# A change to a kernel

A Trainium2 kernel in raw Bass. Each change is traced through the code before it is run; then its result is given, and at the end why.

## The inputs

From the reference program:

~~~python
kernel_name = 'mk_conv_attn_hybrid_d4_conv_nhwc256_r4_23a715'
~~~

The reference program's inputs, by name, type and shape:

~~~text
x: float32 [4, 16, 16, 64]
L0_conv_wq: float32 [64, 8]
L0_conv_bq: float32 [8]
L0_conv_wk: float32 [64, 8]
L0_conv_bk: float32 [8]
L0_conv_wv: float32 [64, 64]
L0_conv_bv: float32 [64]
L0_conv_wo: float32 [64, 64]
L0_conv_bo: float32 [64]
L1_conv_wq: float32 [64, 64]
L1_conv_bq: float32 [64]
L1_conv_wk: float32 [64, 64]
L1_conv_bk: float32 [64]
L1_conv_wv: float32 [64, 64]
L1_conv_bv: float32 [64]
L1_conv_rpb: float32 [8, 13, 13]
L2_ffn_Wr: float32 [64, 8]
L2_ffn_br: float32 [8]
L2_ffn_W1: float32 [8, 64, 128]
L2_ffn_b1: float32 [8, 128]
L2_ffn_W2: float32 [8, 128, 64]
L2_ffn_b2: float32 [8, 64]
L2_ffn_gamma: float32 [64]
L2_ffn_beta: float32 [64]
L3_attn_att_w: float32 [192]
L3_attn_z_w: float32 [64, 128]
L3_attn_z_b: float32 [64]
L3_attn_r_w: float32 [64, 128]
L3_attn_r_b: float32 [64]
L3_attn_f_w: float32 [64, 128]
L3_attn_f_b: float32 [64]
L3_ffn_gate_w: float32 [64, 8]
L3_ffn_gate_b: float32 [8]
L3_ffn_w1: float32 [8, 64, 256]
L3_ffn_b1: float32 [8, 256]
L3_ffn_w2: float32 [8, 256, 64]
L3_ffn_b2: float32 [8, 64]
~~~

## The kernel

This version passes the check below. Parts that the changes do not touch are left out, as marked.

~~~python
from contextlib import ExitStack
import numpy as np
import concourse.bass as bass
from concourse import mybir
P = 128
B, HW, C = 4, 16, 64
N = HW * HW
TB = N // P
T = B * TB
C1 = C + 1
D0 = C // 8
NH, HD, WIN = 8, 8, 7
SPAN = (P // HW + WIN // 2) * HW
OFF = (0, N - SPAN)
NT = 9
KS = NT * HD
VW = 32
MASKED = -1e30
WARM = {"start": 9, "weights": 2, "stacks": 8, "b_norm": 12, "logits": 2, "loads": 4, "routing": 10,
# ... lines 20 to 23 left out
QUAD = 4
# ... lines 25 to 28 left out
E3, F3 = 8, 256
CAP3 = -(-B * N * 5 // (4 * E3))
SLOTS = E3 * CAP3
HALF = SLOTS // P // 2
LN_EPS = 1e-5
F32, F32R, BF16, I32, U32 = (mybir.dt.float32, mybir.dt.float32r, mybir.dt.bfloat16,
# ... lines 35 to 37 left out
AX = mybir.AxisListType
def window_start(i):
    return min(max(i - WIN // 2, 0), HW - WIN)
def columns(*pairs):
    at, where = 0, {}
    for name, width in pairs:
# ... lines 44 to 50 stand in the diff
                   ("gate", E3), ("fb2", E3))
def hybrid_kernel(nc, x, xt, w8, w0, wa, w3, w2a, w2b, cst, bias_q, bias_k, lnw, out):
    ctx = ExitStack()
    with ctx:
        def sb(name, shape, dt=F32):
            return ctx.enter_context(nc.sbuf_tensor(name, shape, dt))
        sems = {}
        def sem(name):
            if name not in sems:
# ... lines 60 to 67 stand in the diff
        identb = sb("identb", [P, P], BF16)
        onesb = sb("onesb", [P, P], BF16)
        bias_mem = sb("bias_mem", [P, 2 * NH * TB * SPAN])
        mid_mem = sb("mid_mem", [P, 7232 + (2 * QUAD - 3) * TB * SPAN])
        half_mem = sb("half_mem", [P, 4992])
        stack_mem = sb("stack_mem", [P, B * NH * N])
        taken = {}
        def view(mem, *shape):
            at = taken.get(id(mem), 0)
            size = int(np.prod(shape[1:]))
            taken[id(mem)] = at + size
            v = mem[0:shape[0], at:at + size]
            if len(shape) == 3:
                return v.rearrange("p (a b) -> p a b", a=shape[1])
            return v.rearrange("p (a b c) -> p a b c", a=shape[1], b=shape[2]) if len(shape) == 4 else v
        def view16(mem, *shape):
            at = taken.get(id(mem), 0)
# ... lines 85 to 96 left out
        mhalf = sb("mhalf", [P, T])
        ident = Cs[:, CST["ident"]]
        X = sb("X", [P, T, C])
        VX = sb("VX", [P, T, C1])
        XT = sb("XT", [C1, B * N])
        A0 = sb("A0", [C1, C1])
        Wvo = sb("Wvo", [C1, C])
        G0 = sb("G0", [C1, B * N])
        S_P = sb("S_P", [P, B, TB, N])
        S_PT = sb("S_PT", [P, B, TB, N])
        nmax = sb("nmax", [P, T])
# ... lines 108 to 121 stand in the diff
        QS, KSt = [stack_mem[0:KS, k * words:(k + 1) * words].bitcast(BF16)
                   .rearrange("r (b h n) -> r b h n", b=B, h=NH) for k in range(2)]
        V1 = view(mid_mem, P, T, NH, VW)
        nm1 = sb("nm1", [P, B, NH, TB], BF16)
        diag1 = view16(half_mem, P, 2, NH, TB * P)
        U1 = view(mid_mem, P, 3, TB * SPAN)
        P1 = view(mid_mem, P, 2 * QUAD, TB * SPAN)
        CT1 = view(mid_mem, P, 2, 512)
        rz1 = sb("rz1", [P, 2, TB * 2, 4])
        ctx1 = sb("ctx1", [P, 2, TB * 2, 4, HD])
# ... lines 132 to 134 left out
        LN_STEPS = [("a", TB * b, TB) for b in range(B)] + \
# ... lines 136 to 209 left out
        SB = view(bias_mem, P, T * P)
        ZT = XHL[:, :, :, :].rearrange("p t k c -> p (t k c)")
        y3 = view(mid_mem, P, T, C)
        sat3 = view(mid_mem, P, T, C)
        nan3 = view(mid_mem, P, T, C)
        wild3 = view(mid_mem, P, T, C)
        Y6 = view(mid_mem, P, T, C)
# ... lines 217 to 219 left out
        def normed(engine, s, b):
            half = b // (B // 2)
            if (s, half) in ON_ACT:
                engine.wait_ge(sem("xn_act"), B // 2 * ON_ACT.index((s, half)) + b % (B // 2) + 1)
# ... lines 224 to 252 stand in the diff
            for b in range(0, B, 2):
                sp.wait_ge(sem("y6"), b + 2)
                for k in range(2):
                    sp.dma_start(o_t[b + k], Y6[:, TB * (b + k):TB * (b + k) + TB, :]) \
                        .then_inc(sem("out_stored"), 16)
            sp.wait_ge(sem("out_stored"), 16 * B)
        @block.sync
        def _(sp):
            sp.dma_start(XT[:, :], xt).then_inc(sem("xt_landed"), 16)
            sp.dma_start(Cs[:, :], cst).then_inc(sem("cst_landed"), 16)
            sp.dma_start(X[:, :, :], x.rearrange("b (q p) c -> p (b q) c", p=P)).then_inc(sem("x_landed"), 16)
# ... lines 264 to 277 stand in the diff
            sp.dma_start(W3s[:, :, :], w3).then_inc(sem("w3_landed"), 16)
            sp.dma_start(W2B[:, :, :, :], w2b).then_inc(sem("w2b_landed"), 16)
            final(sp)
        @block.gpsimd
# ... lines 282 to 287 stand in the diff
                pool.memset(tile, value).then_inc(sem("pool_const"), 1)
            pool.wait_ge(sem("cst_landed"), 16)
# ... lines 290 to 309 stand in the diff
                    (mean2[C:C1, :], 1.0), (ones4[:, :], 1.0), (loads1[:, :], float(N))]):
                if k:
                    pool.wait_ge(sem("later_const"), k)
                pool.memset(tile, value).then_inc(sem("later_const"), 1)
            pool.tensor_copy(prefixb[:, :], Cs[:, CST["prefix"]]).then_inc(sem("later_const"), 1)
            def rstd(s, half=0):
# ... lines 316 to 318 left out
                pool.tensor_tensor(ln_rs[s][:, t], ln_ve[s][:, t], mhalf[:, t], ALU.pow).then_inc(sem("ln_rs"), 1)
                if (s, half) in ON_ACT:
                    pool.wait_ge(sem("ln_rs"), n + 1)
                    pool.wait_ge(sem("ln_nm"), ON_ACT.index((s, half)) + 1)
                    pool.tensor_tensor(ln_nb[s][:, t], ln_nm[s][:, t], ln_rs[s][:, t], ALU.mult) \
# ... lines 324 to 353 left out
            pool.tensor_tensor(SD[:, :, :], ident.unsqueeze(1).to_broadcast([P, T, P]),
                               sid[:, :].unsqueeze(2).to_broadcast([P, T, P]), ALU.mult).then_inc(sem("sd"), 1)
            for h in range(2):
                t = slice(h * T // 2, (h + 1) * T // 2)
                pool.wait_ge(sem("y3"), h + 1)
                pool.tensor_tensor(Y6[:, t, :], y3[:, t, :], X5[:, t, :], ALU.add).then_inc(sem("sum3"), 1)
        @block.tensor
        def _(pe):
            def keep_warm(n, idle):
                for _ in range(n):
                    pe.matmul(idle[:, :].rearrange("p (k q) -> p k q", k=4), onesb[:, :],
                              onesb[:, :].unsqueeze(1).to_broadcast([P, 4, P]), start=True, stop=True)
# ... lines 366 to 374 left out
            def scores(b, lhs, rhs):
                for q in range(TB):
                    last = pe.matmul(bank[4 + b % 2][:, q * N:q * N + N], lhs[:, b * N + q * P:b * N + q * P + P],
                                     rhs[:, b * N:b * N + N], start=True, stop=True)
                return last
            def transpose_p(b):
                for k in range(TB):
                    for q in range(TB):
                        last = pe.transpose(bank[6 + b % 2][:, k * N + q * P:k * N + q * P + P],
                                            S_P[:, b, q, k * P:k * P + P], ident)
                return last
            def attend(b, values, width):
                for k in range(TB):
                    last = pe.matmul(bank[2 + b % 2][0:width, 0:N], values[:, TB * b + k, 0:width],
                                     S_PT[:, b, k, :], start=(k == 0), stop=(k == TB - 1))
                return last
            pe.wait_ge(sem("xt_landed"), 16)
            pe.wait_ge(sem("scaled"), 1)
# ... lines 393 to 463 stand in the diff
                    dst = bank[n % 2][:, q * SPAN:q * SPAN + SPAN]
                    pe.matmul(dst, QS[:, b, h, q * P:q * P + P], KSt[:, b, h, OFF[q]:OFF[q] + SPAN],
                              start=True, stop=False)
                    last = pe.matmul(dst, identb[:, :], biasQb[:, h, q * SPAN:q * SPAN + SPAN],
# ... lines 468 to 491 left out
            def attend1(quad):
                b, half = divmod(quad, NH // QUAD)
                pe.wait_ge(sem("p1"), QUAD * (quad + 1))
                if quad == 0:
                    pe.wait_ge(sem("v1"), 1)
# ... lines 497 to 535 left out
            def self_attention_c(lhs, hand_on, warm, middle):
                for i in range(B + 5):
                    keep_warm(warm.get(i, 0), bank[7])
                    if 0 <= i - 2 < B:
# ... lines 540 to 543 left out
                        scores(b, lhs, XF["c"]).then_inc(sem("att_s"), 1)
# ... lines 545 to 556 left out
                    if 0 <= i - 4 < B:
# ... lines 558 to 561 left out
                        attend(b, XN["c"], C1).then_inc(sem("att_ct_p"), 1)
# ... lines 563 to 575 left out
            for i in range(B + 2):
# ... lines 577 to 585 left out
                if 0 <= i - 1 < B:
# ... lines 587 to 592 left out
                    scores(b, XF["a"], XF["a"]).then_inc(sem("a_s"), 1)
# ... lines 594 to 706 left out
            def turn_y(half):
                if half == 0:
                    pe.wait_ge(sem("sb"), 2)
                pe.wait_ge(sem("yt"), E3 // 2 * (half + 1))
# ... lines 711 to 718 left out
                    pe.wait_ge(sem("sb"), 2)
# ... lines 720 to 772 left out
        def _(act):
            act.dma_start(W8[:, :], w8).then_inc(sem("w8_landed"), 16)
            act.dma_start(W0s[:, :], w0).then_inc(sem("w0_landed"), 16)
            act.wait_ge(sem("a0"), 1)
# ... lines 777 to 810 stand in the diff
                    if n >= 2 * QUAD and n % QUAD == 0:
                        act.wait_ge(sem("av1"), n // QUAD - 1)
                    if h in PE_HEADS:
                        act.wait_ge(sem("s1"), n + 1)
                        act.activation(P1[:, n % (2 * QUAD), :], bank[2 + n % 2][:, 0:TB * SPAN], ACT.Exp) \
                            .then_inc(sem("p1"), 1)
                    else:
                        act.wait_ge(sem("u1"), by_dve(n) + 1)
                        act.activation(P1[:, n % (2 * QUAD), :], U1[:, n % 3, :], ACT.Exp).then_inc(sem("p1"), 1)
                m = n - LAG - 1
                if m >= 0 and m % NH == NH - 1:
# ... lines 822 to 825 left out
                    act.activation(CT1[:, b % 2, :], bank[4 + b % 2][:, :], ACT.Copy).then_inc(sem("ct1"), 1)
            def apply_act(s, src, half):
                act.wait_ge(sem("ln_nb"), ON_ACT.index((s, half)) + 1)
                for t in range(half * T // 2, (half + 1) * T // 2):
                    last = act.activation(XN[s][:, t, 0:C], src[:, t, :], ACT.Identity,
                                          bias=ln_nb[s][:, t:t + 1], scale=ln_rs[s][:, t:t + 1])
                    if t % TB == TB - 1:
                        last.then_inc(sem("xn_act"), 1)
            def attention_act_c(nm, dn, ct, width):
                for i in range(B + 6):
# ... lines 836 to 844 left out
                    if 0 <= i - 2 < B:
                        b = i - 2
                        act.wait_ge(sem("att_nm"), b + 1)
                        for q in range(TB):
                            t = TB * b + q
                            act.activation(S_P[:, b, q, :], bank[4 + b % 2][:, q * N:q * N + N], ACT.Exp,
                                           bias=nm[:, t:t + 1], scale=1.0,
# ... lines 852 to 865 left out
            for i in range(B + 1):
# ... lines 867 to 870 left out
                if i >= 1:
                    b = i - 1
                    act.wait_ge(sem("a_s"), b + 1)
                    act.activation(S_PT[:, b, :, :].rearrange("p k q -> p (k q)"), bank[4 + b % 2][:, :], ACT.Exp,
                                   scale=float(C) ** -0.5).then_inc(sem("a_exp"), 1)
# ... lines 876 to 889 left out
            act.wait_ge(sem("pool_const"), 3)
            act.activation(table[:, :], mhalf[0:1, 0:1], ACT.Gelu).then_inc(sem("table"), 1)
# ... lines 892 to 895 left out
            for i in range(0, B * TOPK, TOPK):
                e = act.value_load(slot_e[0:1, i:i + 1], min_val=0, max_val=E2 - 1)
                act.activation(W1sel[:, i, :], WAs[:, bass.ds(e * F2, F2)], ACT.Copy).then_inc(sem("sel_a"), 1)
# ... lines 899 to 909 left out
            for b in range(B):
                act.wait_ge(sem("d_xf_p"), b + 1)
                act.activation(XF["d"][0:C, b * N:b * N + N], bank[b][0:C, 0:N], ACT.Copy).then_inc(sem("d_xf"), 1)
# ... lines 913 to 917 left out
            act.activation(ex3[:, :, :], d3[:, :, :], ACT.Exp).then_inc(sem("ex3"), 1)
            act.wait_ge(sem("sb_p"), 1)
            for h in range(2):
                act.activation(SB[:, h * 512:h * 512 + 512], bank[6 + h][:, :], ACT.Copy).then_inc(sem("sb"), 1)
            act.wait_ge(sem("gathered"), T)
            for c, at, width in ((0, 0, 512), (2, 1024, 256)):
                act.activation(XB[:, at:at + width], bank[c][:, 0:width], ACT.Copy).then_inc(sem("xb"), 1)
# ... lines 925 to 929 left out
            for e in range(E3 + 1):
                if e < E3:
# ... lines 932 to 934 left out
                    act.activation(H3[:, e % 3, 0, :], UP3[0][e % 2][:, 0:CAP3], ACT.Relu,
                                   bias=Cs[:, CST["fb1"]][:, 2 * e:2 * e + 1]).then_inc(sem("h3"), 1)
                if e == 5:
                    y_high(0)
                if e >= 1:
                    f = e - 1
                    act.wait_ge(sem("down3"), f + 1)
                    act.activation(YT[:, f * CAP3:f * CAP3 + CAP3], bank[f % 2][0:C, 0:CAP3], ACT.Identity,
                                   bias=WAs[0:C, WA["fb2"]][:, f:f + 1]).then_inc(sem("yt"), 1)
            y_high(1)
            act.wait_ge(sem("scattered"), SLOTS // P)
            act.activation(ZT[:, 0:512], bank[6][:, :], ACT.Copy).then_inc(sem("zt"), 1)
            for h in range(2):
                t = slice(h * T // 2, (h + 1) * T // 2)
                act.wait_ge(sem("y3"), h + 1)
                act.activation(wild3[:, t, :], y3[:, t, :], ACT.Abs, scale=0.0).then_inc(sem("wild3"), 1)
        @block.vector
        def _(dve):
            steps = [0]
            def counted(ins):
                steps[0] += 1
                ins.then_inc(sem("vector_step"), 1)
                return steps[0]
            def then(ins):
                dve.wait_ge(sem("vector_step"), counted(ins))
            dve.memset(onesb[:, :], 1.0).then_inc(sem("onesb"), 1)
            dve.wait_ge(sem("onesb"), 1)
# ... lines 962 to 1027 stand in the diff
                                  bank[n % 2][:, 0:TB * SPAN].rearrange("p (q k) -> p q k", q=TB),
                                  AX.X, ALU.max, negate=True).then_inc(sem("nm1"), 1)
            def biased(n):
                dve.wait_ge(sem("s1"), n + 1)
                if n == 0:
# ... lines 1033 to 1035 left out
                dve.tensor_tensor(U1[:, n % 3, :], bank[2 + n % 2][:, 0:TB * SPAN], biasK[:, n % NH, :], ALU.add) \
                    .then_inc(sem("u1"), 1)
            def finish1_reciprocal(b):
                dve.wait_ge(sem("turn1"), b + 1)
                v = bank[6][:, :].rearrange("p (j g w) -> p j g w", j=2 * TB, g=4)
                counted(dve.reciprocal(rz1[:, b % 2, :, :], v[:, :, :, HD]))
            def finish1_divide(b):
                v = bank[6][:, :].rearrange("p (j g w) -> p j g w", j=2 * TB, g=4)
                dve.wait_ge(sem("vector_step"), steps[0])
# ... lines 1045 to 1053 left out
            def blocks_of(s, k):
                n = LN_STEPS.index((s, k * T // 2, T // 2) if s != "a" else (s, TB * k, TB))
                first, blocks = LN_STEPS[n][1:]
# ... lines 1057 to 1062 left out
            def aggregate(s, k):
                blocks, n = blocks_of(s, k)
                t = slice(blocks[0], blocks[-1] + 1)
                dve.wait_ge(sem("vector_step"), steps[0])
# ... lines 1067 to 1070 left out
                dve.tensor_scalar(ln_ve[s][:, t], ln_mv[s][:, t, 1], LN_EPS, None, ALU.add).then_inc(sem("ln_ve"), 1)
# ... lines 1072 to 1074 left out
            def stats(s, src, ready, count, k):
# ... lines 1076 to 1111 left out
            def maxima_c(b):
                dve.wait_ge(sem("att_s"), b + 1)
                t = slice(TB * b, TB * b + TB)
                rows = bank[4 + b % 2][:, :].rearrange("p (q k) -> p q k", q=TB)
                dve.tensor_reduce(nmaxc[:, t], rows, AX.X, ALU.max, negate=True).then_inc(sem("att_nm"), 1)
# ... lines 1117 to 1138 left out
            dve.tensor_scalar(mean2[0:C, :], msum[:, :], 1.0 / N, None, ALU.mult).then_inc(sem("mean2"), 1)
            dve.wait_ge(sem("r_logits"), 1)
            dve.tensor_reduce(col[:, 0:1], bank[4][0:B, 0:E2], AX.X, ALU.max, negate=True).then_inc(sem("r_nm"), 1)
            dve.wait_ge(sem("r_exp"), 1)
            then(dve.reciprocal(col[:, 2:3], col[:, 1:2]))
            dve.tensor_scalar(lg[:, 1, :], lg[:, 0, :], col[:, 2:3], None, ALU.mult).then_inc(sem("r_rw"), 1)
# ... lines 1145 to 1149 left out
            dve.tensor_reduce(col[:, 3:4], lg[:, 3, :], AX.X, ALU.max, negate=True).then_inc(sem("r_nm"), 1)
# ... lines 1151 to 1154 left out
            dve.tensor_scalar(col[:, 6:7], lg[:, 6, 0:1], -1.0, None, ALU.mult).then_inc(sem("r_nm"), 1)
            then(dve.max_index(top_i[:, :], lg[:, 6, :], lg[:, 5, :]))
            id4 = ident[0:B, 0:B].unsqueeze(2).to_broadcast([B, B, TOPK])
            dve.tensor_tensor(spread[:, 1, :, :], top_i[:, 0:TOPK].unsqueeze(1).to_broadcast([B, B, TOPK]), id4,
                              ALU.mult).then_inc(sem("r_spread"), 1)
# ... lines 1160 to 1162 left out
            dve.tensor_tensor(spread[:, 0, :, :], lg[:, 7, 4:4 + TOPK].unsqueeze(1).to_broadcast([B, B, TOPK]), id4,
                              ALU.mult).then_inc(sem("r_spread"), 1)
# ... lines 1165 to 1185 left out
            for i in range(B + 1):
# ... lines 1187 to 1193 left out
                if i >= 1:
                    b = i - 1
                    dve.wait_ge(sem("u_turned"), b + 1)
                    dve.tensor_tensor(U[:, TB * b:TB * b + TB, :],
                                      bank[6 + b % 2][:, 0:TB * C].rearrange("p (q c) -> p q c", q=TB),
                                      XN["b"][:, TB * b:TB * b + TB, 0:C], ALU.add).then_inc(sem("u"), 1)
                if i == B - 1:
                    stats("u", U, "u", B // 2, 0)
            def x4_of(half):
# ... lines 1203 to 1209 left out
                dve.tensor_tensor(X4[:, t, :], un[:, t, :], X3b[:, t, :], ALU.add).then_inc(sem("x4"), 1)
# ... lines 1211 to 1217 left out
            def x5_of(b):
# ... lines 1219 to 1225 left out
                dve.scalar_tensor_tensor(out=X5[:, t, :], in0=gs[:, t, :], scalar=0.5, in1=X4[:, t, :],
                                         op0=ALU.mult, op1=ALU.add).then_inc(sem("x5"), 1)
# ... lines 1228 to 1248 left out
            rows = bank[4][:, 0:T * E3].rearrange("p (t e) -> p t e", t=T)
# ... lines 1250 to 1252 left out
            dve.tensor_tensor(d3[:, :, :], rows, per_expert(mx3[:, :]), ALU.subtract).then_inc(sem("d3"), 1)
            dve.wait_ge(sem("d3"), 1)
            rev = Cs[:, CST["rev"]].rearrange("p (t e) -> p t e", t=T)
            first = Cs[:, CST["first"]].rearrange("p (t e) -> p t e", t=T)
# ... lines 1257 to 1266 left out
            dve.tensor_copy(twice[:, :], Cs[:, CST["twice"]]).then_inc(sem("xl"), 1)
# ... lines 1268 to 1271 left out
            dve.scalar_tensor_tensor(out=sid[:, :], in0=number[:, :], scalar=float(CAP3), in1=sid[:, :],
                                     op0=ALU.is_le, op1=ALU.mult).then_inc(sem("sid"), 1)
# ... lines 1274 to 1287 left out
            dve.wait_ge(sem("sb"), 2)
# ... lines 1289 to 1294 left out
            def y_low(half):
                j = slice(half * HALF, (half + 1) * HALF)
                dve.wait_ge(sem("yh"), half + 1)
                dve.tensor_tensor(YHL[:, j, 1, :], TURN_Y[half][:, 0:HALF * C].rearrange("p (j c) -> p j c", j=HALF),
                                  YHL[:, j, 0, :].bitcast(F32), ALU.subtract).then_inc(sem("yl"), 1)
            for e in range(E3):
# ... lines 1301 to 1303 left out
                dve.tensor_scalar(H3[:, e % 3, 1, :], UP3[1][e % 2][:, 0:CAP3],
                                  Cs[:, CST["fb1"]][:, 2 * e + 1:2 * e + 2], 0.0, ALU.add, ALU.max).then_inc(sem("h3_v"), 1)
# ... lines 1306 to 1317 left out
            for h, t in enumerate(halves):
                dve.wait_ge(sem("z_turned"), h + 1)
                dve.tensor_tensor(y3[:, t, :], bank[h][:, 0:T // 2 * C].rearrange("p (q c) -> p q c", q=T // 2),
                                  gate3[:, t].unsqueeze(2).to_broadcast([P, T // 2, C]), ALU.mult).then_inc(sem("y3"), 1)
            for h, t in enumerate(halves):
                dve.wait_ge(sem("y3"), h + 1)
                then(dve.tensor_tensor(nan3[:, t, :], y3[:, t, :], y3[:, t, :], ALU.is_equal))
                then(dve.scalar_tensor_tensor(out=sat3[:, t, :], in0=y3[:, t, :], scalar=1e4, in1=nan3[:, t, :],
                                              op0=ALU.min, op1=ALU.mult))
                then(dve.scalar_tensor_tensor(out=sat3[:, t, :], in0=sat3[:, t, :], scalar=-1e4, in1=X5[:, t, :],
                                              op0=ALU.max, op1=ALU.add))
# ... lines 1329 to 1331 left out
def pack(pairs, where, rows, width):
    a = np.zeros((rows, width), np.float32)
    for name, value in pairs.items():
        a[:value.shape[0], where[name]] = value
# ... lines 1336 to 1343 stand in the diff
    start = np.array([window_start(i) for i in range(HW)])
    n = np.arange(N)
    i, j = n // HW, n % HW
    ok = (i[None] >= start[i][:, None]) & (i[None] < start[i][:, None] + WIN) & \
         (j[None] >= start[j][:, None]) & (j[None] < start[j][:, None] + WIN)
    full = np.full((NH, N, N), MASKED, np.float32)
    qi, ki = np.nonzero(ok)
# ... lines 1351 to 1353 left out
        k[:, :, s, :] = full[:, OFF[s]:OFF[s] + SPAN, s * P:s * P + P].transpose(2, 0, 1)
    return q.reshape(P, NH, TB * SPAN), k.reshape(P, NH, TB * SPAN)
def kernel(**inputs):
    import concourse.bacc as bacc
# ... lines 1358 to 1370 stand in the diff
        "fb1": a["L3_ffn_b1"].reshape(E3, 2, P).transpose(2, 0, 1).reshape(P, E3 * 2),
        "twice": np.tile(np.eye(C, dtype=np.float32), (2, 1)),
        "slot": (1 + p[:, None] + P * np.arange(10)[None]).astype(np.float32),
    }, CST, P, CST_W)
    w8 = np.concatenate([with_bias(a["L0_conv_wq"], a["L0_conv_bq"]).T,
                         with_bias(a["L0_conv_wk"], a["L0_conv_bk"]).T], 1)
    wvT = np.zeros((C1, C1), np.float32)
    wvT[:C] = with_bias(a["L0_conv_wv"], a["L0_conv_bv"]).T
# ... lines 1379 to 1386 stand in the diff
    att = a["L3_attn_att_w"]
    y3 = np.zeros((C1, C1), np.float32)
    y3[np.arange(C), np.arange(C)] = att[2 * C:]
    y3[C, :C] = att[C:2 * C]
    y3[:C, C] = att[:C]
    gw = np.concatenate([a["L3_attn_z_w"], a["L3_attn_r_w"], a["L3_attn_f_w"]], 0)
    gbias = np.concatenate([a["L3_attn_z_b"], a["L3_attn_r_b"], a["L3_attn_f_b"]])
    wa = pack({
        "w1": np.concatenate([a["L2_ffn_W1"].transpose(1, 0, 2).reshape(C, E2 * F2),
                              a["L2_ffn_b1"].reshape(1, E2 * F2)]),
        "wr": with_bias(a["L2_ffn_Wr"], a["L2_ffn_br"]),
        "b2": a["L2_ffn_b2"].T,
        "y3": y3,
        "gx": with_bias(gw[:, :C].T, gbias),
# ... lines 1401 to 1404 left out
    arrays = {
        "x": a["x"].reshape(B, N, C), "xt": with_bias(a["x"].reshape(B * N, C).T, np.ones(B * N, np.float32)), "w8": w8, "w0": w0, "wa": wa,
        "w3": np.tile(a["L3_ffn_w1"].transpose(1, 0, 2), (2, 1, 1)),
# ... lines 1408 to 1419 left out
~~~

## The check

Each version is built for the chip and then run in the instruction-level simulator with its race detector on. The run must end, and the outputs must be finite and agree with the reference within bounds. A version can fail by a data race, a semaphore race, a deadlock, NaN or inf, wrong values, a read of memory that it has not written, or a refusal by the build. The simulator fills memory that was never written with NaN and refuses most reads of bytes that still belong to an earlier tile.

## Change 1, to the kernel above

~~~diff
--- before.py
+++ after.py
@@ -44,7 +44,7 @@
         where[name] = slice(at, at + width)
         at += width
     return where, at
-CST, CST_W = columns(("ident", P), ("prefix", P), ("pair", C), ("rev", T * E3),
+CST, CST_W = columns(("ident", P), ("prefix", P), ("pair", C), ("unpair", C), ("rev", T * E3),
                      ("first", T * E3), ("slot", 10), ("expert", T * E3), ("fb1", E3 * 2), ("twice", C))
 W0, W0_W = columns(("wvT", C1), ("wo", C), ("wqk1", 2 * C), ("wv1", C))
 WA, WA_W = columns(("w1", E2 * F2), ("wr", E2), ("b2", E2), ("y3", C1), ("gx", 3 * C), ("ga", 3 * C),
@@ -60,8 +60,7 @@
                 sems[name] = ctx.enter_context(nc.semaphore(name))
             return sems[name]
         bank = [ctx.enter_context(nc.psum_tensor(f"bank{i}", [P, 512], F32)) for i in range(8)]
-        q_parts = nc.dram_tensor("q_parts", (B, 3, C, N), BF16, kind="Internal").ap()
-        k_parts = nc.dram_tensor("k_parts", (B, 5, C, N), BF16, kind="Internal").ap()
+        qk_parts = nc.dram_tensor("qk_parts", (B, 5, 2 * C, N), BF16, kind="Internal").ap()
         W8 = sb("W8", [D0, 2 * C1])
         W0s = sb("W0s", [C1, W0_W])
         Cs = sb("Cs", [P, CST_W])
@@ -108,14 +107,13 @@
         rden = sb("rden", [P, T])
         X1 = sb("X1", [P, T, C])
         gn_st = sb("gn_st", [C, B, 6])
-        gn_mv = sb("gn_mv", [C, B, 3])
+        gn_mv = sb("gn_mv", [C, B, 2])
+        gn_e = sb("gn_e", [C1, B, 2])
         gn_g = sb("gn_g", [C, B, 3])
         gn_v = sb("gn_v", [C, B])
-        gn_sq = sb("gn_sq", [C, B])
         gn_r = sb("gn_r", [C, B])
         gn_nb = sb("gn_nb", [C, B])
         XN1 = sb("XN1", [C1, B * N])
-        QK = view(mid_mem, P, B * N)
         qkr = view(mid_mem, P, B * N)
         part = view16(half_mem, P, 3, B * N)
         words = B * NH * N // 2
@@ -224,29 +222,22 @@
             else:
                 others = sum((s, h) in ON_ACT for h in range(half))
                 engine.wait_ge(sem(s + "_xn"), b + 1 - B // 2 * others)
+        QK_BANK = (5, 6, 5, 6)
         UP3 = ((bank[3], bank[4]), (bank[5], bank[2]))
         TURN_Y = (bank[6], bank[3])
         block = ctx.enter_context(nc.Block())
         o_t = out.rearrange("b (q p) c -> b p q c", p=P)
-        def store(queue, b, target, source, parts):
-            queue.wait_ge(sem("qk_part"), 3 * b + parts)
-            queue.dma_start(target.rearrange("i r n -> r i n"), source[:, 0:parts, b * N:b * N + N]) \
+        def store_parts(queue, b, parts, at):
+            queue.wait_ge(sem("qk_part"), 2 * b + parts - 1)
+            queue.dma_start(qk_parts[b, at:at + parts].rearrange("i r n -> r i n"), part[:, 0:parts, b * N:b * N + N]) \
                 .then_inc(sem(f"parts_stored{b}"), 16)
-        def store_queries(queue, b):
-            store(queue, b, q_parts[b], part[0:C], 3)
-        def store_keys(queue, b):
-            store(queue, b, k_parts[b, 0:3], part[C:2 * C], 3)
-        def store_repeated(queue, b):
-            store(queue, b, k_parts[b, 3:5], part[C:2 * C], 2)
         def load_stack(queue, b, pieces):
-            queue.wait_ge(sem(f"parts_stored{b}"), 3 * 16)
-            for piece in pieces:
-                if piece == "queries":
-                    rows = q_parts[b].rearrange("i (d h) n -> (i d) (h n)", h=NH)
-                    stack, rows = QS, rows.unsqueeze(0).to_broadcast([3, 3 * HD, NH * N])
-                else:
-                    rows = k_parts[b, piece:piece + 3].rearrange("i (d h) n -> (i d) (h n)", h=NH)
-                    stack = KSt[3 * HD * piece:3 * HD * piece + 3 * HD]
+            queue.wait_ge(sem(f"parts_stored{b}"), 2 * 16)
+            for kind, piece in pieces:
+                side, stack = (0, QS) if kind == "queries" else (1, KSt)
+                first = 0 if kind == "queries" else piece
+                stack = stack[3 * HD * piece:3 * HD * piece + 3 * HD]
+                rows = qk_parts[b, first:first + 3].rearrange("i (d s h) n -> s (i d) (h n)", d=HD, s=2)[side]
                 queue.dma_start(stack[:, b, :, :].rearrange("r h n -> r (h n)"), rows) \
                     .then_inc(sem(f"stack_landed{b}"), 16)
         def final(sp):
@@ -264,14 +255,13 @@
             sp.dma_start(biasQ[:, :, :], bias_q).then_inc(sem("biasQ_landed"), 16)
             sp.dma_start(biasK[:, :, :], bias_k).then_inc(sem("biasK_landed"), 16)
             sp.dma_start(WAs[:, :], wa).then_inc(sem("wa_landed"), 16)
-            store_repeated(sp, 0)
-            store_queries(sp, 0)
-            load_stack(sp, 0, ("queries", 1))
+            store_parts(sp, 0, 2, 3)
+            store_parts(sp, 0, 3, 0)
+            load_stack(sp, 0, [("keys", 1), ("queries", 0), ("queries", 1)])
             for b in range(1, B):
-                store_repeated(sp, b)
-                store_queries(sp, b)
-                store_keys(sp, b)
-                load_stack(sp, b, ("queries", 0, 1, 2))
+                store_parts(sp, b, 2, 3)
+                store_parts(sp, b, 3, 0)
+                load_stack(sp, b, [(kind, piece) for piece in range(3) for kind in ("queries", "keys")])
             sp.wait_ge(sem("x2_done"), B)
             sp.dma_start(W2A[:, :, :], w2a).then_inc(sem("w2a_landed"), 16)
             sp.dma_start(gb[:, :, :], lnw.unsqueeze(0).to_broadcast([P, 2, C])).then_inc(sem("gb_landed"), 16)
@@ -282,6 +272,7 @@
         def _(pool):
             for k, (tile, value) in enumerate([
                     (VX[:, :, C:C1], 1.0), (XN1[C:C1, :], 1.0), (mhalf[:, :], -0.5),
+                    (gn_e[C:C1, :, 0], 0.0), (gn_e[C:C1, :, 1], LN_EPS),
                     (V1[:, :, :, HD:VW], 0.0), (V1[:, :, :, HD:HD + 1], 1.0)]):
                 if k:
                     pool.wait_ge(sem("pool_const"), k)
@@ -290,20 +281,26 @@
             pool.tensor_copy(identb[:, :], ident).then_inc(sem("pool_const"), 1)
             pool.wait_ge(sem("biasQ_landed"), 16)
             pool.tensor_copy(biasQb[:, :, :], biasQ[:, :, :]).then_inc(sem("pool_const"), 1)
+            def group_rstd(b):
+                pool.wait_ge(sem("gn_v"), b + 1)
+                pool.tensor_tensor(gn_r[:, b:b + 1], gn_v[:, b:b + 1], mhalf[0:C, 0:1], ALU.pow) \
+                    .then_inc(sem("gn_rstd"), 1)
+            group_rstd(0)
             pool.wait_ge(sem("biasK_landed"), 16)
-            pool.wait_ge(sem("pool_const"), 7)
+            pool.wait_ge(sem("pool_const"), 9)
             some_heads = slice(PE_HEADS[0], NH, PE_HEADS[1] - PE_HEADS[0])
             pool.tensor_copy(bias_part[:, 0, :, :], biasK[:, some_heads, :]).then_inc(sem("bias_part"), 1)
             pool.wait_ge(sem("bias_part"), 1)
             pool.tensor_tensor(bias_rest[:, :, :], biasK[:, some_heads, :], bias_part[:, 0, :, :], ALU.subtract) \
                 .then_inc(sem("bias_part"), 1)
-            pool.wait_ge(sem("gn_step"), 2)
-            pool.tensor_tensor(gn_r[:, :], gn_v[:, :], mhalf[0:C, 0:B], ALU.pow).then_inc(sem("gn_rstd"), 1)
+            group_rstd(1)
             pool.wait_ge(sem("bias_part"), 2)
             pool.tensor_copy(bias_part[:, 1, :, :], bias_rest[:, :, :]).then_inc(sem("bias_part"), 1)
+            group_rstd(2)
             pool.wait_ge(sem("bias_part"), 3)
             pool.tensor_tensor(bias_part[:, 2, :, :], bias_rest[:, :, :], bias_part[:, 1, :, :], ALU.subtract) \
                 .then_inc(sem("bias_part"), 1)
+            group_rstd(3)
             for k, (tile, value) in enumerate([
                     (XN["a"][:, :, C:C1], 1.0), (XN["c"][:, :, C:C1], 1.0), (XF["a"][C:C1, :], 1.0),
                     (XF["b"][C:C1, :], 1.0),
@@ -393,71 +390,102 @@
             for b in range(B):
                 pe.matmul(bank[b][0:C1, 0:N], A0[:, :], XT[:, b * N:b * N + N], start=True, stop=True) \
                     .then_inc(sem("g0_p"), 1)
-            for i in range(B + 2):
-                if i < B:
-                    pe.wait_ge(sem("g0"), i + 1)
-                    if i >= 2:
-                        pe.wait_ge(sem("exp0"), 2 * (i - 1))
-                    scores(i, G0, XT).then_inc(sem("s0"), 1)
-                if i == 1:
-                    pe.wait_ge(sem("wvo_s"), 1)
-                    for t in range(T):
-                        last = pe.matmul(bank[7][:, t * C:t * C + C], XT[:, t * P:t * P + P], Wvo[:, :],
-                                         start=True, stop=True)
-                    last.then_inc(sem("vx_p"), 1)
-                if 0 <= i - 1 < B:
-                    b = i - 1
-                    pe.wait_ge(sem("exp0"), 2 * b + 2)
-                    if b == 0:
-                        pe.wait_ge(sem("cst_landed"), 16)
-                    if b == 1:
-                        pe.wait_ge(sem("vx"), 1)
-                    if b >= 2:
-                        pe.wait_ge(sem("pt0"), b - 1)
-                    transpose_p(b).then_inc(sem("pt0_p"), 1)
-                if 0 <= i - 2 < B:
-                    b = i - 2
-                    pe.wait_ge(sem("pt0"), b + 1)
-                    if b == 0:
-                        pe.wait_ge(sem("pool_const"), 1)
-                        pe.wait_ge(sem("vx"), 1)
-                    if b < 2:
-                        pe.wait_ge(sem("g0"), b + 3)
-                    else:
-                        pe.wait_ge(sem("x1"), b - 1)
-                    for q in range(TB):
-                        for k in range(TB):
-                            last = pe.matmul(bank[2 + b % 2][:, q * C1:q * C1 + C1], S_PT[:, b, k, q * P:q * P + P],
-                                             VX[:, TB * b + k, :], start=(k == 0), stop=(k == TB - 1))
-                    last.then_inc(sem("o0"), 1)
-            for b in range(B):
+            def scores0(b):
+                pe.wait_ge(sem("g0"), b + 1)
+                if b >= 2:
+                    pe.wait_ge(sem("exp0"), 2 * (b - 1))
+                scores(b, G0, XT).then_inc(sem("s0"), 1)
+            def values0():
+                pe.wait_ge(sem("wvo_s"), 1)
+                for t in range(T):
+                    last = pe.matmul(bank[7][:, t * C:t * C + C], XT[:, t * P:t * P + P], Wvo[:, :],
+                                     start=True, stop=True)
+                last.then_inc(sem("vx_p"), 1)
+            def turn_p0(b):
+                pe.wait_ge(sem("exp0"), 2 * b + 2)
+                if b == 0:
+                    pe.wait_ge(sem("cst_landed"), 16)
+                if b == 1:
+                    pe.wait_ge(sem("vx"), 1)
+                if b >= 2:
+                    pe.wait_ge(sem("pt0"), b - 1)
+                transpose_p(b).then_inc(sem("pt0_p"), 1)
+            def attend0(b):
+                pe.wait_ge(sem("pt0"), b + 1)
+                if b == 0:
+                    pe.wait_ge(sem("pool_const"), 1)
+                    pe.wait_ge(sem("vx"), 1)
+                if b < 2:
+                    pe.wait_ge(sem("g0"), b + 3)
+                else:
+                    pe.wait_ge(sem("x1"), b - 1)
+                for q in range(TB):
+                    for k in range(TB):
+                        last = pe.matmul(bank[2 + b % 2][:, q * C1:q * C1 + C1], S_PT[:, b, k, q * P:q * P + P],
+                                         VX[:, TB * b + k, :], start=(k == 0), stop=(k == TB - 1))
+                last.then_inc(sem("o0"), 1)
+            def turn_x1(b):
                 pe.wait_ge(sem("x1"), b + 1)
                 for q in range(TB):
-                    last = pe.transpose(bank[4 + b][0:C, q * P:q * P + P], X1[:, TB * b + q, :], ident)
+                    at = b % 2 * N + q * P
+                    last = pe.transpose(bank[b // 2][0:C, at:at + P], X1[:, TB * b + q, :], ident)
                 last.then_inc(sem("x1t_p"), 1)
-            pe.wait_ge(sem("gn_step"), 1)
-            pe.matmul(bank[0][0:C, 0:3 * B], Cs[0:C, CST["pair"]], gn_mv[:, :, :].rearrange("c b k -> c (b k)"),
-                      start=True, stop=True).then_inc(sem("gn_pair"), 1)
-            for b in range(B):
-                pe.wait_ge(sem("xn1_a" if b % 2 else "xn1"), b // 2 + 1)
+            def pair(b):
+                pe.wait_ge(sem("gn_e"), b + 1)
                 if b == 0:
                     pe.wait_ge(sem("pool_const"), 5)
+                at = N + 4 * b
+                pe.matmul(bank[3][0:C, at:at + 2], Cs[0:C1, CST["pair"]], gn_e[:, b, :], start=True, stop=True)
+                pe.matmul(bank[3][0:C, at + 2:at + 3], Cs[0:C, CST["unpair"]], gn_e[0:C, b, 0:1],
+                          start=True, stop=True).then_inc(sem("gn_pair"), 1)
+            def project(b):
+                pe.wait_ge(sem("xn1"), b + 1)
+                if b == 0:
+                    pe.wait_ge(sem("pool_const"), 7)
                     pe.wait_ge(sem("scaled"), 2)
-                pe.matmul(bank[b][:, 0:N], W0s[:, W0["wqk1"]], XN1[:, b * N:b * N + N], start=True, stop=True) \
-                    .then_inc(sem("qk_p"), 1)
+                    pe.wait_ge(sem("nm0"), B)
+                if b == 1:
+                    pe.wait_ge(sem("exp0"), 2 * B)
+                pe.matmul(bank[QK_BANK[b]][:, b // 2 * N:b // 2 * N + N], W0s[:, W0["wqk1"]], XN1[:, b * N:b * N + N],
+                          start=True, stop=True).then_inc(sem("qk_p"), 1)
+            scores0(0)
+            values0()
+            turn_p0(0)
+            scores0(1)
+            attend0(0)
+            scores0(2)
+            turn_x1(0)
+            turn_p0(1)
+            scores0(3)
+            pair(0)
+            turn_p0(2)
+            attend0(1)
+            project(0)
+            turn_x1(1)
+            attend0(2)
+            turn_p0(3)
+            pair(1)
+            turn_x1(2)
+            attend0(3)
+            project(1)
+            pair(2)
+            turn_x1(3)
+            project(2)
+            pair(3)
+            project(3)
             for t in range(T):
-                last = pe.matmul(bank[4][:, t * C:t * C + C], XN1[:, t * P:t * P + P], W0s[:, W0["wv1"]],
+                last = pe.matmul(bank[7][:, t * C:t * C + C], XN1[:, t * P:t * P + P], W0s[:, W0["wv1"]],
                                  start=True, stop=True)
             last.then_inc(sem("v1_p"), 1)
             def max_scores(b, h):
                 n = b * NH + h
                 if n == 0:
-                    keep_warm(WARM["stacks"], bank[7])
+                    keep_warm(WARM["stacks"], bank[0])
                 if h == 0:
-                    pe.wait_ge(sem(f"stack_landed{b}"), 4 * 16)
+                    pe.wait_ge(sem(f"stack_landed{b}"), 6 * 16)
                     if b == 0:
-                        pe.wait_ge(sem("pool_const"), 7)
-                        pe.wait_ge(sem("qkf"), B - 1)
+                        pe.wait_ge(sem("pool_const"), 9)
+                        pe.wait_ge(sem("qk_rest"), B)
                 if n >= 2:
                     pe.wait_ge(sem("nm1"), n - 1)
                 for q in range(TB):
@@ -777,34 +805,53 @@
             act.activation(A0[:, :], bank[6][0:C1, 0:C1], ACT.Copy, scale=float(D0) ** -0.5) \
                 .then_inc(sem("scaled"), 1)
             act.wait_ge(sem("w0_landed"), 16)
-            wq = W0s[:, W0["wqk1"].start:W0["wqk1"].start + C]
+            wq = W0s[:, W0["wqk1"]].rearrange("c (d s h) -> c d s h", d=HD, s=2)[:, :, 0, :]
             act.activation(wq, wq, ACT.Copy, scale=float(HD) ** -0.5).then_inc(sem("scaled"), 1)
             for b in range(B):
                 act.wait_ge(sem("g0_p"), b + 1)
                 act.activation(G0[:, b * N:b * N + N], bank[b][0:C1, 0:N], ACT.Copy).then_inc(sem("g0"), 1)
-            for i in range(B):
-                if i == 1:
-                    act.wait_ge(sem("vx_p"), 1)
-                    act.activation(VX[:, :, 0:C], bank[7][:, :].rearrange("p (t c) -> p t c", t=T), ACT.Copy) \
-                        .then_inc(sem("vx"), 1)
-                act.wait_ge(sem("nm0"), i + 1)
+            def exp0(b):
+                act.wait_ge(sem("nm0"), b + 1)
                 for q in range(TB):
-                    t = TB * i + q
-                    act.activation(S_P[:, i, q, :], bank[4 + i % 2][:, q * N:q * N + N], ACT.Exp,
+                    t = TB * b + q
+                    act.activation(S_P[:, b, q, :], bank[4 + b % 2][:, q * N:q * N + N], ACT.Exp,
                                    bias=nmax[:, t:t + 1]).then_inc(sem("exp0"), 1)
-            act.wait_ge(sem("gn_step"), 3)
-            act.wait_ge(sem("gn_rstd"), 1)
-            for b in (1, 3):
-                act.activation(XN1[0:C, b * N:b * N + N], bank[4 + b][0:C, 0:N], ACT.Identity,
-                               bias=gn_nb[:, b:b + 1], scale=gn_r[:, b:b + 1]).then_inc(sem("xn1_a"), 1)
-            for b in range(1, B):
+            def turned_p0(b):
+                act.wait_ge(sem("pt0_p"), b + 1)
+                act.activation(S_PT[:, b, :, :].rearrange("p k q -> p (k q)"), bank[6 + b % 2][:, :], ACT.Copy) \
+                    .then_inc(sem("pt0"), 1)
+            def normed0(b):
+                act.wait_ge(sem("gn_nb"), b + 1)
+                at = b % 2 * N
+                act.activation(XN1[0:C, b * N:b * N + N], bank[b // 2][0:C, at:at + N], ACT.Identity,
+                               bias=gn_nb[:, b:b + 1], scale=gn_r[:, b:b + 1]).then_inc(sem("xn1"), 1)
+            def high_part(b):
                 act.wait_ge(sem("qk_p"), b + 1)
-                act.activation(QK[:, b * N:b * N + N], bank[b][:, 0:N], ACT.Copy).then_inc(sem("qkf"), 1)
-            store_keys(act, 0)
-            load_stack(act, 0, (0, 2))
+                act.activation(part[:, 0, b * N:b * N + N], bank[QK_BANK[b]][:, b // 2 * N:b // 2 * N + N], ACT.Copy) \
+                    .then_inc(sem("part_high"), 1)
+            exp0(0)
+            act.wait_ge(sem("vx_p"), 1)
+            act.activation(VX[:, :, 0:C], bank[7][:, :].rearrange("p (t c) -> p t c", t=T), ACT.Copy) \
+                .then_inc(sem("vx"), 1)
+            turned_p0(0)
+            exp0(1)
+            exp0(2)
+            turned_p0(1)
+            turned_p0(2)
+            normed0(0)
+            exp0(3)
+            high_part(0)
+            turned_p0(3)
+            normed0(1)
+            high_part(1)
+            normed0(2)
+            high_part(2)
+            load_stack(act, 0, [("keys", 0), ("keys", 2), ("queries", 2)])
+            normed0(3)
+            high_part(3)
             act.wait_ge(sem("v1_p"), 1)
             act.activation(V1[:, :, :, 0:HD],
-                           bank[4][:, :].rearrange("p (t h d) -> p t h d", t=T, h=NH), ACT.Copy).then_inc(sem("v1"), 1)
+                           bank[7][:, :].rearrange("p (t h d) -> p t h d", t=T, h=NH), ACT.Copy).then_inc(sem("v1"), 1)
             for n in range(B * NH + LAG + 2):
                 b, h = divmod(n, NH)
                 if b < B:
@@ -962,66 +1009,73 @@
             dve.tensor_copy(onesf[:, :], onesb[:, :]).then_inc(sem("onesb"), 1)
             dve.wait_ge(sem("wvo"), 1)
             dve.tensor_copy(Wvo[:, :], bank[7][0:C1, 0:C]).then_inc(sem("wvo_s"), 1)
-            for i in range(B + 2):
-                if i < B:
-                    dve.wait_ge(sem("s0"), i + 1)
-                    dve.tensor_reduce(nmax[:, TB * i:TB * i + TB],
-                                      bank[4 + i % 2][:, :].rearrange("p (q k) -> p q k", q=TB),
-                                      AX.X, ALU.max, negate=True).then_inc(sem("nm0"), 1)
-                if 0 <= i - 1 < B:
-                    b = i - 1
-                    dve.wait_ge(sem("pt0_p"), b + 1)
-                    dve.tensor_copy(S_PT[:, b, :, :].rearrange("p k q -> p (k q)"), bank[6 + b % 2][:, :]) \
-                        .then_inc(sem("pt0"), 1)
-                if 0 <= i - 2 < B:
-                    b = i - 2
-                    v = bank[2 + b % 2][:, 0:TB * C1].rearrange("p (q c) -> p q c", q=TB)
-                    dve.wait_ge(sem("o0"), b + 1)
-                    then(dve.reciprocal(rden[:, TB * b:TB * b + TB], v[:, :, C]))
-                    if b == 0:
-                        dve.wait_ge(sem("x_landed"), 16)
-                    for q in range(TB):
-                        t = TB * b + q
-                        last = dve.scalar_tensor_tensor(
-                            out=X1[:, t, :], in0=v[:, q, 0:C], scalar=rden[:, t:t + 1],
-                            in1=X[:, t, :], op0=ALU.mult, op1=ALU.add)
-                    last.then_inc(sem("x1"), 1)
-            stats = []
-            for b in range(B):
+            def maximum0(b):
+                dve.wait_ge(sem("s0"), b + 1)
+                dve.tensor_reduce(nmax[:, TB * b:TB * b + TB], bank[4 + b % 2][:, :].rearrange("p (q k) -> p q k", q=TB),
+                                  AX.X, ALU.max, negate=True).then_inc(sem("nm0"), 1)
+            def update0(b):
+                v = bank[2 + b % 2][:, 0:TB * C1].rearrange("p (q c) -> p q c", q=TB)
+                dve.wait_ge(sem("o0"), b + 1)
+                then(dve.reciprocal(rden[:, TB * b:TB * b + TB], v[:, :, C]))
+                if b == 0:
+                    dve.wait_ge(sem("x_landed"), 16)
+                for q in range(TB):
+                    t = TB * b + q
+                    last = dve.scalar_tensor_tensor(
+                        out=X1[:, t, :], in0=v[:, q, 0:C], scalar=rden[:, t:t + 1],
+                        in1=X[:, t, :], op0=ALU.mult, op1=ALU.add)
+                last.then_inc(sem("x1"), 1)
+            def group_moments(b):
+                at = b % 2 * N
                 dve.wait_ge(sem("x1t_p"), b + 1)
-                stats.append(counted(dve.bn_stats(gn_st[:, b, :], bank[4 + b][0:C, 0:N])))
-            for b in range(B):
-                dve.wait_ge(sem("vector_step"), stats[b])
-                last = counted(dve.bn_aggr(gn_mv[:, b, 0:2], gn_st[:, b, :]))
-            dve.wait_ge(sem("vector_step"), last)
-            dve.tensor_tensor(gn_mv[:, :, 2], gn_mv[:, :, 0], gn_mv[:, :, 0], ALU.mult).then_inc(sem("gn_step"), 1)
-            dve.wait_ge(sem("gn_pair"), 1)
-            then(dve.tensor_copy(gn_g[:, :, :].rearrange("c b k -> c (b k)"), bank[0][0:C, 0:3 * B]))
-            then(dve.tensor_tensor(gn_sq[:, :], gn_g[:, :, 0], gn_g[:, :, 0], ALU.mult))
-            then(dve.scalar_tensor_tensor(out=gn_v[:, :], in0=gn_g[:, :, 1], scalar=LN_EPS, in1=gn_g[:, :, 2],
-                                          op0=ALU.add, op1=ALU.add))
-            dve.tensor_tensor(gn_v[:, :], gn_v[:, :], gn_sq[:, :], ALU.subtract).then_inc(sem("gn_step"), 1)
-            dve.wait_ge(sem("gn_rstd"), 1)
-            dve.scalar_tensor_tensor(out=gn_nb[:, :], in0=gn_g[:, :, 0], scalar=-1.0, in1=gn_r[:, :],
-                                     op0=ALU.mult, op1=ALU.mult).then_inc(sem("gn_step"), 1)
-            dve.wait_ge(sem("gn_step"), 3)
-            for b in (0, 2):
-                dve.tensor_scalar(XN1[0:C, b * N:b * N + N], bank[4 + b][0:C, 0:N], gn_r[:, b:b + 1],
-                                  gn_nb[:, b:b + 1], ALU.mult, ALU.add).then_inc(sem("xn1"), 1)
-            for b in range(B):
+                then(dve.bn_stats(gn_st[:, b, :], bank[b // 2][0:C, at:at + N]))
+                then(dve.bn_aggr(gn_mv[:, b, :], gn_st[:, b, :]))
+                counted(dve.tensor_copy(gn_e[0:C, b, 0:1], gn_mv[:, b, 0:1]))
+                dve.scalar_tensor_tensor(out=gn_e[0:C, b, 1:2], in0=gn_mv[:, b, 0:1], scalar=gn_mv[:, b, 0:1],
+                                         in1=gn_mv[:, b, 1:2], op0=ALU.mult, op1=ALU.add).then_inc(sem("gn_e"), 1)
+            def group_variance(b):
+                at = N + 4 * b
+                dve.wait_ge(sem("gn_pair"), b + 1)
+                then(dve.tensor_copy(gn_g[:, b, :], bank[3][0:C, at:at + 3]))
+                dve.scalar_tensor_tensor(out=gn_v[:, b:b + 1], in0=gn_g[:, b, 0:1], scalar=gn_g[:, b, 2:3],
+                                         in1=gn_g[:, b, 1:2], op0=ALU.mult, op1=ALU.add).then_inc(sem("gn_v"), 1)
+            def group_offset(b):
+                dve.wait_ge(sem("gn_rstd"), b + 1)
+                dve.tensor_tensor(gn_nb[:, b:b + 1], gn_g[:, b, 2:3], gn_r[:, b:b + 1], ALU.mult) \
+                    .then_inc(sem("gn_nb"), 1)
+            def lower_parts(b):
                 c = slice(b * N, b * N + N)
-                if b == 0:
-                    dve.wait_ge(sem("qk_p"), 1)
-                    whole = bank[0][:, 0:N]
-                else:
-                    dve.wait_ge(sem("qkf"), b)
-                    whole = QK[:, c]
-                dve.tensor_copy(part[:, 0, c], whole).then_inc(sem("qk_part"), 1)
-                dve.wait_ge(sem("qk_part"), 3 * b + 1)
-                then(dve.tensor_tensor(qkr[:, c], whole, part[:, 0, c], ALU.subtract))
+                dve.wait_ge(sem("part_high"), b + 1)
+                dve.tensor_tensor(qkr[:, c], bank[QK_BANK[b]][:, b // 2 * N:b // 2 * N + N], part[:, 0, c], ALU.subtract) \
+                    .then_inc(sem("qk_rest"), 1)
+                dve.wait_ge(sem("qk_rest"), b + 1)
                 dve.tensor_copy(part[:, 1, c], qkr[:, c]).then_inc(sem("qk_part"), 1)
-                dve.wait_ge(sem("qk_part"), 3 * b + 2)
+                dve.wait_ge(sem("qk_part"), 2 * b + 1)
                 dve.tensor_tensor(part[:, 2, c], qkr[:, c], part[:, 1, c], ALU.subtract).then_inc(sem("qk_part"), 1)
+            maximum0(0)
+            maximum0(1)
+            update0(0)
+            maximum0(2)
+            group_moments(0)
+            group_variance(0)
+            maximum0(3)
+            group_offset(0)
+            update0(1)
+            lower_parts(0)
+            group_moments(1)
+            update0(2)
+            group_variance(1)
+            group_offset(1)
+            group_moments(2)
+            update0(3)
+            lower_parts(1)
+            group_variance(2)
+            group_offset(2)
+            group_moments(3)
+            lower_parts(2)
+            group_variance(3)
+            group_offset(3)
+            lower_parts(3)
             def maxima(n):
                 dve.wait_ge(sem("mx1"), n + 1)
                 dve.tensor_reduce(nm1[:, n // NH, n % NH, :],
@@ -1336,8 +1390,9 @@
     return a
 def with_bias(w, b):
     return np.concatenate([w, b[None, :]], 0)
-def feature_head(w):
-    return w.reshape(*w.shape[:-1], NH, HD).swapaxes(-1, -2).reshape(w.shape)
+def feature_side_head(wq, wk):
+    both = [w.reshape(-1, NH, HD).swapaxes(1, 2) for w in (wq, wk)]
+    return np.stack(both, 2).reshape(-1, 2 * NH * HD)
 def bias_tables(rpb):
     q = np.full((P, NH, TB, SPAN), MASKED, np.float32)
     k = np.full((P, NH, TB, SPAN), MASKED, np.float32)
@@ -1358,13 +1413,15 @@
     from concourse.bass_utils import run_bass_kernel_spmd
     a = {k: np.ascontiguousarray(np.asarray(v)) for k, v in inputs.items()}
     p = np.arange(P)
-    pair = np.zeros((C, C), np.float32)
+    pair = np.zeros((C1, C), np.float32)
     for c in range(C):
         pair[c, c // 2 * 2:c // 2 * 2 + 2] = 0.5
+    pair[C] = 1.0
     cst = pack({
         "ident": np.eye(P, dtype=np.float32),
         "prefix": (p[:, None] <= p[None]).astype(np.float32),
         "pair": pair,
+        "unpair": -pair,
         "rev": np.tile(np.arange(E3, 0, -1, dtype=np.float32), (P, T)),
         "first": np.tile(np.arange(E3, dtype=np.float32) * CAP3, (P, T)),
         "expert": np.tile(np.arange(E3, dtype=np.float32), (P, T)),
@@ -1379,8 +1436,8 @@
     wvT[C, C] = 1.0
     w0 = pack({
         "wvT": wvT, "wo": with_bias(a["L0_conv_wo"], a["L0_conv_bo"]),
-        "wqk1": with_bias(np.concatenate([feature_head(a["L1_conv_wq"].T), feature_head(a["L1_conv_wk"].T)], 1),
-                          np.concatenate([feature_head(a["L1_conv_bq"]), feature_head(a["L1_conv_bk"])])),
+        "wqk1": feature_side_head(with_bias(a["L1_conv_wq"].T, a["L1_conv_bq"]),
+                                  with_bias(a["L1_conv_wk"].T, a["L1_conv_bk"])),
         "wv1": with_bias(a["L1_conv_wv"].T, a["L1_conv_bv"]),
     }, W0, C1, W0_W)
     bias_q, bias_k = bias_tables(a["L1_conv_rpb"])
~~~

### Trace

1. Hunks in order.
- CST gains "unpair" (64 columns).
- `q_parts`, `k_parts` become one DRAM tensor `qk_parts` (4, 5, 128, 256).
- `gn_mv` shrinks, `gn_e` [65, 4, 2] is new, `gn_sq` and the view `QK` go; the `mid_mem` views from `qkr` to `CT1` move down 1024 words.
- `QK_BANK = (5, 6, 5, 6)`; `store_parts` and `load_stack` rewritten; `parts_stored` 32, `stack_landed` 96.
- Sync: two stores per batch, three loads for b=0, six otherwise.
- GpSimd: two memsets of `gn_e[64]`; `pool_const` counts rise by 2; `group_rstd` per batch.
- TensorE: interleaved; `turn_x1` to banks 0, 1; `pair` to bank 3; `project` to banks 5, 6; V1 matmuls to bank 7; `keep_warm` to bank 0.
- ScalarE: strided `wq`; takes the `S_PT` copies, `normed0`, `high_part`; V1 from bank 7.
- VectorE: per-batch functions.
- Host: `pair` gets row 64, "unpair", `feature_side_head`.

2. Counts. `pool_const`: seven memsets, `identb` 8, `biasQb` 9. `pair(0)` needs memsets 4 and 5 and waits for 5. The wait for 3 before Gelu still names `mhalf`, which `group_rstd(0)` reads after the memset chain has waited past 3. `qk_part` rises twice per batch: `parts=2` waits 2b+1 (part 1, made after `part_high`), `parts=3` waits 2b+2. `stack_landed0` is 3 loads from sync plus 3 from ScalarE, 96. All agree.

3. Progress. Does any engine wait in a circle? TensorE `pair(0)` needs `gn_e` 1, which needs `x1t_p` 1, issued earlier. `project(0)` needs `xn1` 1 (`normed0(0)`, after `turned_p0(2)`, whose `turn_p0(2)` precedes) and `nm0` 4 (`scores0(3)` precedes). `attend0(1)` needs `pt0` 2, given before `normed0(0)`. `turn_p0(3)` needs `exp0` 8, which follows `normed0(0)` only. ScalarE's `load_stack(act, 0)` needs `qk_part` 2 from `lower_parts(0)`. `lower_parts(2)` needs `high_part(2)`, ahead of that load. No cycle appears.

4. Bank 0. `turn_x1(0)` follows `x1` 1, hence `attend0(0)` with `g0` 3, so G0's read is done. `turn_x1(1)` writes columns 256 to 512; does `normed0(0)` still read 0 to 256? `project(0)` waited `xn1` 1 just before. The `keep_warm` in `max_scores` follows `project(3)` with `xn1` 4. Closed.

5. Bank 1. `turn_x1(2)` writes 0:256; G0's read of bank 1 is covered by `g0` 2. `turn_x1(3)` is `bank[1][0:64, 256:512]`, partitions 0 to 63. `normed0(2)` on ScalarE reads `bank[1][0:C, 0:256]`, the same quadrants, and increments `xn1` to 3. TensorE order is `project(1)`, `pair(2)`, `turn_x1(3)`, `project(2)`. Waits before `turn_x1(3)`: `xn1` 2, `exp0` 8, `gn_e` 3, `x1` 4. The wait for `xn1` 3 comes in `project(2)`, after the transposes. Does `x1` 4 imply it? `update0(3)` on VectorE follows `group_moments(2)` and precedes `group_variance(2)`, so it knows nothing of `normed0(2)`. In the other direction `normed0(2)` waits `gn_nb` 3, from `group_offset(2)`, which rests on `gn_pair` 3 from `pair(2)`, issued before `turn_x1(3)`; VectorE first waits `x1t_p` 4 in `group_moments(3)`, after `group_offset(2)`. No semaphore orders the write and the read. The columns are disjoint; the Trainium skill, page "PSUM — Partial Sum Buffer", states that two engines on one bank and quadrant collide even at disjoint columns. In practice the transposes run early, since the read waits a trip through VectorE and GpSimd, but the pair is unordered.

6. Bank 3. `attend0(1)` writes 0:130, `pair(b)` writes 256+4b onward. `pair(0)` follows `gn_e` 1; G0's read of bank 3 (`g0` 4) is earlier on ScalarE than `exp0(0)`, which TensorE awaited. `group_variance(0)` reads `bank[3][0:64, 256:259]` after `gn_pair` 1. `attend0(1)` waits `pt0` 2 and `g0` 4; before it `turn_p0(2)` waits `exp0` 6 and `pt0` 1. `exp0(2)` needs `nm0` 3, and `maximum0(2)` precedes `group_moments(0)` and `group_variance(0)`. `turned_p0(1)` depends on TensorE only. So nothing TensorE has seen covers `group_variance(0)`, and `attend0(1)` writes all 128 partitions of bank 3 while VectorE may read it. Both become ready just after `pair(0)`, so real overlap is plausible. This is earlier than step 5. `pair(1)` waits `gn_e` 2, after `update0(1)`, fine. `attend0(3)` follows `turn_x1(2)` with `x1` 3; `update0(2)` precedes `group_variance(1)`, so that read is unordered against `attend0(3)` too. `pair(2)` waits `gn_e` 3, while `update0(3)` reads bank 3 right after `group_moments(2)`: unordered a third time, disjoint columns.

7. Bank 2. `attend0(2)` waits `x1` 1, closing `update0(0)`.

8. Banks 4, 5. `scores0(2)` waits `exp0` 2, `scores0(3)` waits `exp0` 4. `project(0)` writes `bank[5][:, 0:256]`, where `scores0(3)` put q=0 of batch 3. Its waits are `xn1` 1, `pool_const` 7, `scaled` 2, `nm0` 4. `nm0` 4 covers `maximum0(3)`, the VectorE reader. The ScalarE reader is `exp0(3)`, which reads `bank[5][:, 0:256]` and stands after `normed0(0)` in ScalarE's order. `xn1` 1 is raised by `normed0(0)`, so `exp0(3)` starts as `project(0)` is released. The line `pe.wait_ge(sem("exp0"), 2 * B)` is under `if b == 1`, not b == 0. Earlier TensorE waits reach `exp0` 6 only; `turn_p0(3)` with 8 comes later. `exp0(3)` waits only `nm0` 4. The matmul and the activation touch the same bytes with no order on any schedule: a true write-after-read race that would replace batch 3's scores.

9. Bank 6. `project(1)` overwrites 0:256, last read by `turned_p0(2)`; `attend0(3)` waited `pt0` 4. The `exp0` wait there guards nothing in bank 6, which matches the gap in step 8. `project(2)` writes bank 5 at 256:512 after `xn1` 3, which follows `high_part(0)`; `lower_parts(0)` precedes `gn_e` 2. `project(3)` follows `gn_e` 4, after `lower_parts(1)`. Those close.

10. Bank 7. `values0` waits `wvo_s`; `turn_p0(1)` waits `vx`; `turn_p0(3)` waits `pt0` 2; V1 matmuls follow `pt0` 4. Covered.

11. `gn_e`. The mean copy is `counted` on `vector_step`, and only the next VectorE instruction raises `gn_e`. `pair(0)` reads both columns on that one count; the Trainium skill does not say that the later completion proves the earlier write. A possible report, earlier than the others, of the same kind.

12. Values. Pair gives mean m and E[x²]+eps (row 64 times `LN_EPS`); unpair on rows 0:64 gives -m; `gn_v` = m·(-m)+E+eps; `gn_nb` = -m·rstd. Column order (d, s, h) agrees among host, `wq` and `load_stack`. Keys take parts (0,1,2), (1,2,0), (2,0,1) against queries (0,1,2): all nine products. TensorE's lines using banks 2 to 5 after `max_scores` are left out.

13. Weighing. No deadlock, count error or value error shows in the printed lines. The bank-level overlaps of steps 5 and 6 depend on disjoint columns being counted; step 8 overlaps in bytes and is unordered on every schedule. The forecast is a data race, at the latest `project(0)` writing bank 5 against `exp0(3)`.

Verdict before the run: it fails with a data race (chance of passing: 4 in 100).

### Result

The version failed with a data race.

~~~text
PsumBankConflict: PSUM bank conflict (core 0): PE WRITE(bank3) and the earlier DVE READ(bank3) both use PSUM bank 3, partitions 0-31, and nothing orders them: the earlier instruction is DVE instruction #14 and engine PE is only synchronized with DVE instructions through #13.
Prior Instruction I-1973 : DVE TensorCopy wait:S[gn_pair]>=1 out=[dt.float32@gn_g_set:[[12, 64], [1, 3]]] in=[dt.float32@bank3_set+256:[[512, 64], [1, 3]]]  update:S[vector_step]++1
Current Instruction I-369 :  PE Matmult wait:S[g0]>=4 out=[dt.float32@bank3_set:[[512, 128], [1, 65]]] in=[dt.float32@VX_set+130:[[520, 128], [1, 65]], dt.float32@S_PT_set+512:[[2048, 128], [1, 128]]] start_tensor_calc=True stop_tensor_calc=False tile_size=(128, 128) tile_position=(0, 0) 
~~~

## Trying a fix

Step 6 found this fault. The DVE TensorCopy waiting `gn_pair` 1 (instruction #14) is the copy in `group_variance(0)`; the PE Matmult waiting `g0` 4 opens `attend0(1)`, with PE synchronized only through #13. The repair also closes step 6's other two gaps and those of steps 5 and 8.

~~~diff
--- before.py
+++ after.py
@@ -416,4 +416,6 @@
                     pe.wait_ge(sem("pool_const"), 1)
                     pe.wait_ge(sem("vx"), 1)
+                if b % 2:
+                    pe.wait_ge(sem("gn_v"), (b + 1) // 2)
                 if b < 2:
                     pe.wait_ge(sem("g0"), b + 3)
@@ -433,4 +435,6 @@
             def pair(b):
                 pe.wait_ge(sem("gn_e"), b + 1)
+                if b == 2:
+                    pe.wait_ge(sem("x1"), B)
                 if b == 0:
                     pe.wait_ge(sem("pool_const"), 5)
@@ -445,5 +449,4 @@
                     pe.wait_ge(sem("scaled"), 2)
                     pe.wait_ge(sem("nm0"), B)
-                if b == 1:
                     pe.wait_ge(sem("exp0"), 2 * B)
                 pe.matmul(bank[QK_BANK[b]][:, b // 2 * N:b // 2 * N + N], W0s[:, W0["wqk1"]], XN1[:, b * N:b * N + N],
@@ -470,6 +473,6 @@
             project(1)
             pair(2)
+            project(2)
             turn_x1(3)
-            project(2)
             pair(3)
             project(3)
~~~

`gn_v` 1 and 2 put `attend0(1)` and `attend0(3)` behind the statistics copies, and `x1` 4 puts `pair(2)` behind `update0(3)`. `project(0)` now waits for `exp0` 8, and `turn_x1(3)` follows the `xn1` 3 wait. Each awaited increment rests only on TensorE work issued earlier, so no circle appears, and no count changes. The remaining risk is a fault in left-out code, or one that this stop hid; passing is more likely than not. Chance of passing: 77 in 100.

The patched version passed the check.

The run confirms that the patched version passes the check; it was not run on a chip. The patch cures the fault and gives up overlaps between accesses to one bank, such as `project(0)` beside `exp0(3)`. Since TensorE works in order, its waits also hold back later work in other banks, such as `turn_x1(1)` behind `exp0` 8. "Each awaited increment rests only on TensorE work issued earlier" is false: `exp0` 8 also rests on `gn_rstd` 1, which GpSimd raises behind `biasQ_landed`. No run tested alone the wait of `attend0(3)` for `gn_v` 2 or the lines for `pair(2)`, `project(0)` and `turn_x1(3)`.

## Why change 1 failed

The rule is that of the Trainium skill, page "PSUM — Partial Sum Buffer": two engines must be ordered per bank and quadrant, even at disjoint columns. Where they overlap in time, the chip raises `PSUM_COLLISION` (status 1004) and the reader can get wrong data.

Before the change, one pair matmul for all batches wrote `bank[0]` after the last `attend0` work. TensorE's next write there was the first projection, which waited for `xn1` 1. VectorE raised that only after it had copied the statistics out, so the read was always finished.

The trace in hindsight. Step 6 decided the case: it named the reported pair and placed it earlier than the overlap of step 5.

Step 13 leaned on step 8 and left open whether disjoint columns are counted; the message shows that they are. The races of steps 5 and 8 and the other two gaps of step 6 hold by the code, but no run reported them, since the check stopped earlier. The doubt of step 11 brought no report: the `gn_e` lines stand unchanged in the patched version, which settles nothing about the chip. The timing remarks in steps 5 and 6 ("run early", "real overlap is plausible") were guesses. Step 12 left TensorE's later uses of banks 2 to 5 to left-out lines.

To carry over. When a change parks a small matmul result in spare columns of a PSUM bank that TensorE still writes for another purpose, check for each reader that the next TensorE write to that bank and quadrant is ordered after that read, by its own wait or by an earlier wait on TensorE. Disjoint columns give no protection.
